# A change to a kernel

A Trainium2 kernel in raw Bass. Each change is traced through the code before it is run; then its result is given, and at the end why.

## The inputs

The reference program's inputs, by name, type and shape:

~~~text
x: float32 [4, 512, 512]
ctx_1024: float32 [4, 512, 256]
L0_attn_Wq: float32 [512, 2048]
L0_attn_bq: float32 [2048]
L0_attn_Wk: float32 [512, 128]
L0_attn_bk: float32 [128]
L0_attn_Wv: float32 [512, 128]
L0_attn_bv: float32 [128]
L0_attn_Wo: float32 [2048, 512]
L0_attn_bo: float32 [512]
L0_xattn_Wq: float32 [128, 256]
L0_xattn_bq: float32 [128]
L0_xattn_Wk: float32 [128, 256]
L0_xattn_bk: float32 [128]
L0_ffn_gate_W_packed: int32 [4096, 256]
L0_ffn_gate_scales: float32 [4096, 16]
L0_ffn_up_W_packed: int32 [4096, 256]
L0_ffn_up_scales: float32 [4096, 16]
L0_ffn_down_W_packed: int32 [512, 2048]
L0_ffn_down_scales: float32 [512, 128]
~~~

## The kernel

This version passes the check below. Parts that the changes do not touch are left out, as marked.

~~~python
from contextlib import ExitStack
import numpy as np
import concourse.bass as bass
from concourse import mybir
F32 = mybir.dt.float32
F32R = mybir.dt.float32r
I32 = mybir.dt.int32
ACT = mybir.ActivationFunctionType
ALU = mybir.AluOpType
AX = mybir.AxisListType
P = 128
EPS = 1e-5
def decoder_layer(nc, x_in, ctx_in, wq_in, bq_in, wk_in, bk_in, wv_in, bv_in, wo_in, bo_in, xwq_in, xbq_in, xwk_in,
                  xbk_in, gate_in, gate_s_in, up_in, up_s_in, down_in, down_s_in, out):
    B, S, D = x_in.shape
    C = ctx_in.shape[2]
    HD = wk_in.shape[1]
    H = wq_in.shape[1] // HD
    F = gate_in.shape[0]
    NT = S // P
    KC = D // P
    CC = C // P
    SCALE = float(1.0 / np.sqrt(np.float32(HD)))
# ... lines 24 to 31 stand in the diff
    NG = 256
    NCH = NG // P
    G = F // NG
    STEPS = G * B
    UNITS = 3 * NCH
    UNITS_AT = [[0, 2], [1, 3], [4, 5], []]
    ORDER = [u for at in UNITS_AT for u in at]
    BLK = 32
# ... lines 40 to 43 left out
    with ctx:
        def sem(name):
            return ctx.enter_context(nc.semaphore(name))
        def keep(name, shape, dt=F32):
            return ctx.enter_context(nc.sbuf_tensor(name, shape, dt))
        psum = [ctx.enter_context(nc.psum_tensor(f"bank{n}", [P, 512], F32)) for n in range(8)]
        acc = psum[0:4]
        ps_s = psum[4:6]
        ps_t = psum[6]
        ps_qv = psum[7]
        x = keep("x", [P, B * NT, D])
        ident = keep("ident", [P, P])
        neg_half = keep("neg_half", [P, NT])
        stats = keep("stats", [P, NT, 6])
        mv = keep("mv", [P, NT, 2])
# ... lines 59 to 65 stand in the diff
        wo_loaded = [sem(f"wo_loaded{n}") for n in range(2)]
        packed_loaded = [sem(f"packed_loaded{n}") for n in range(2)]
        scales_loaded = sem("scales_loaded")
        const_made = sem("const_made")
        once_mm = sem("once_mm")
        once_hi = sem("once_hi")
        once_lo = sem("once_lo")
# ... lines 73 to 76 left out
        h_ready = sem("h_ready")
# ... lines 78 to 80 left out
        item_pre = sem("item_pre")
        item_hi = sem("item_hi")
        item_lo = sem("item_lo")
# ... lines 84 to 86 left out
        l3_mm = sem("l3_mm")
        l3_hi = sem("l3_hi")
        l3_lo = sem("l3_lo")
# ... lines 90 to 103 left out
        pt_lo_made = sem("pt_lo_made")
# ... lines 105 to 112 left out
        scales_times4 = sem("scales_times4")
# ... lines 114 to 122 left out
        w_lo_made = sem("w_lo_made")
# ... lines 124 to 134 left out
        def mm3(pe, bank, w, m, start, stop):
            pe.matmul(bank, w[0], m[0], start=start, stop=False, skip_group_check=True)
            pe.matmul(bank, w[0], m[1], start=False, stop=False, skip_group_check=True)
            return pe.matmul(bank, w[1], m[0], start=False, stop=stop, skip_group_check=True)
        START = 1
# ... lines 140 to 147 left out
        def at_least_0(n):
            return max(n, 0) if isinstance(n, int) else n
        def hold(engine):
            engine.sem_inc(held, 1)
        def f32(ap):
            return ap.bitcast(F32)
# ... lines 154 to 160 left out
        def layer_norm_scale(dve, n, xt):
            dve.wait_ge(ln_rstd, n + 1)
            for t in range(NT):
                dve.tensor_scalar(hn[:, t, :], xt(t), mv[:, t, 0:1], rstd[:, t:t + 1], ALU.subtract,
                                  ALU.mult).then_inc(h_ready, 1)
        def layer_norm_rstd(pool, n):
            pool.wait_ge(ln_mv, n * NT + NT)
            hold(pool)
# ... lines 169 to 174 stand in the diff
            def pair(name, shape):
                return sb(name + "_hi", shape, F32R), sb(name + "_lo", shape, F32R)
            hT = pair("hT", [P, KC, S])
# ... lines 178 to 193 stand in the diff
            xq = pair("xq", [P, S])
# ... lines 195 to 198 left out
            wq = [pair(f"wq{n}", [P, KC, HD]) for n in range(2)]
# ... lines 200 to 205 stand in the diff
            pT = [pair(f"pT{n}", [P, NT, S]) for n in range(2)]
# ... lines 207 to 216 left out
            def last_use(b, per, h):
# ... lines 218 to 225 stand in the diff
                for i in range(2, LOOP0):
# ... lines 227 to 236 left out
            def ln_index(b, second, more=True):
                if second:
                    return b * 2 + (2 if more else 1)
                return 0 if isinstance(b, int) and b == 0 else b * 2 - 1
# ... lines 241 to 266 stand in the diff
                def iteration(b, i, par, more):
# ... lines 268 to 271 left out
                    if at_work(i, 1, H):
                        p = 1 - par
                        sp.wait_ge(wo_lo_made, last_use(b, H, i - 1))
# ... lines 275 to 283 stand in the diff
                    pipeline(sp, b, iteration, more)
# ... lines 285 to 330 left out
            def _(pe):
                start(pe, pe_started)
                pe.wait_ge(const_made, 3)
                pe.wait_ge(small_loaded, 16 * SMALL_LOADS)
                for n in range(2):
                    for c in range(CC):
                        mm = pe.transpose(ps_qv[:, (n * CC + c) * P:(n * CC + c + 1) * P],
                                          xw[:, n, c * P:(c + 1) * P], ident[:])
# ... lines 339 to 345 stand in the diff
                            mm = pe.transpose(bank[:, c * P:(c + 1) * P], hn[:, n, c * P:(c + 1) * P], ident[:])
                    elif n < KEY:
                        pe.wait_ge(ctx_loaded, b * 16 + 16)
                        for m in range(2):
                            for c in range(CC):
# ... lines 351 to 369 stand in the diff
                    mm.then_inc(item_mm, 1)
                def item_in_pipeline(b, i, n):
# ... lines 372 to 378 stand in the diff
                def queries(b, i, par, half):
# ... lines 380 to 386 stand in the diff
                            pe.wait_ge(at_lo_made, START + b * H + i - 2)
# ... lines 388 to 390 left out
                    if half:
                        mm.then_inc(q_mm, 1)
# ... lines 393 to 411 left out
                def iteration(b, i, par, more):
                    for j in range(NT):
                        if at_work(i, 2, H + 1):
# ... lines 415 to 420 left out
                            mm.then_inc(t_mm, 1)
                        if j == 0 and at_work(i, 4, H):
                            project(b, i, par, 0)
                        if j < 2 and at_work(i, 3, H):
                            h, p = i - 3, 1 - par
                            if j == 0:
# ... lines 427 to 433 stand in the diff
                                    pe.wait_ge(q_lo_made, START + b * H + i)
# ... lines 435 to 437 left out
                            if j:
                                mm.then_inc(pv_mm, 1)
# ... lines 440 to 452 left out
                def scores(b, h, p, j):
                    cross = isinstance(h, int) and h == XH
# ... lines 455 to 461 stand in the diff
                    mm3(pe, ps_s[j % 2][:], (qq[0][:, j * P:(j + 1) * P], qq[1][:, j * P:(j + 1) * P]),
                        (kk[0][:], kk[1][:]), True, True).then_inc(s_mm, 1)
                def second_layernorm(b, more):
                    for t in range(NT):
                        pe.wait_ge(h_ready, START + ln_index(b, True, more) * NT + t + 1)
# ... lines 467 to 496 left out
            @blk.scalar
# ... lines 498 to 511 stand in the diff
                        act.activation(hT[0][:, :, n * P:(n + 1) * P], bank[:].rearrange("p (c n) -> p c n", c=KC),
                                       ACT.Copy).then_inc(item_hi, 1)
                    elif n < KEY:
                        m = n - CTX
# ... lines 516 to 521 stand in the diff
                def query_hi(b, i, par):
                    act.wait_ge(q_mm, START + b * H + i + 1)
                    act.wait_ge(s_mm, START + b * TILES + at_least_0(i - 1) * NT)
# ... lines 525 to 596 left out
                def batch(b, more):
                    pipeline(act, b, iteration, more)
                    if more:
                        for n in ITEMS_AFTER:
# ... lines 601 to 615 stand in the diff
                    dve.wait_ge(item_mm, START + b * ITEMS + n + 1)
# ... lines 617 to 628 stand in the diff
                                                f32(hT[0][:, :, cols]), ALU.subtract)
                    elif n < KEY:
                        for m in range(2):
                            cols = slice((2 * (n - CTX) + m) * P, (2 * (n - CTX) + m + 1) * P)
                            ins = dve.tensor_tensor(
                                ctxT[1][:, :, cols],
                                bank[:, m * CC * P:(m + 1) * CC * P].rearrange("p (c n) -> p c n", c=CC),
                                f32(ctxT[0][:, :, cols]), ALU.subtract)
# ... lines 637 to 643 stand in the diff
                                                       op0=ALU.add, op1=ALU.subtract)
                    ins.then_inc(item_lo, 1)
# ... lines 646 to 699 left out
                def first_heads(b, before):
# ... lines 701 to 705 left out
                    for j in range(NT):
# ... lines 707 to 709 left out
                            query_lo(b, 1, 1)
# ... lines 711 to 723 stand in the diff
                    dve.wait_ge(bo_added, b * NT + NT)
# ... lines 725 to 728 left out
                    if more:
                        dve.wait_ge(item_mm, START + (b + 1) * ITEMS + LN1 + NT)
                    dve.wait_ge(att_added, b * NT + NT)
# ... lines 732 to 738 stand in the diff
                            item_lo_part(b + 1, n, ITEM_BANK[n], pre=False)
# ... lines 740 to 745 left out
        with ExitStack() as ffn:
            def sb(name, shape, dt=F32):
                return ffn.enter_context(nc.sbuf_tensor(name, shape, dt))
# ... lines 749 to 752 left out
            wu = [pair(f"wu{n}", [P, NCH, KC, P]) for n in range(2)]
# ... lines 754 to 763 stand in the diff
            dq_w = sb("dq_w", [P, 2, 512])
            bank_g, bank_u = psum[0:2], psum[2:4]
            bank_d = psum[4:6]
# ... lines 767 to 775 stand in the diff
            def unit_index(g, n):
# ... lines 777 to 794 stand in the diff
                sp.wait_ge(stored, 16 * B)
# ... lines 796 to 812 stand in the diff
                    pool.tensor_tensor(dq_g[:, r, :], dq_g[:, r, :], dq_f[:, r, :], ALU.add).then_inc(dq_sum, 1)
                    pool.wait_ge(dq_value, START + u + 1)
                    pool.wait_ge(w_mm, START + at_least_0(u - 1))
                    if k < 2 * NCH:
                        sc = (gate_s, up_s)[k // NCH][:, bass.ds(g * NCH + k % NCH, 1), :]\
                            .rearrange("p a k -> p (a k)").unsqueeze(2).to_broadcast([P, D // BLK, BLK])
                        ins = pool.tensor_tensor(dq_w[:, r, :].rearrange("p (k e) -> p k e", e=BLK),
                                                 dq_c[:, r, :].rearrange("p (k e) -> p k e", e=BLK), sc, ALU.mult)
                    else:
                        j = k - 2 * NCH
                        sc = down_s[:, :, bass.ds(g * (NG // BLK) + j * (P // BLK), P // BLK)]\
                            .unsqueeze(3).to_broadcast([P, KC, P // BLK, BLK])
                        ins = pool.tensor_tensor(
# ... lines 826 to 851 stand in the diff
                def gate_up(g, gp, b, n):
# ... lines 853 to 858 stand in the diff
                            mm = mm3(pe, bank[:], (w[0][:, n, c, :], w[1][:, n, c, :]),
                                     (h3T[0][:, c, b * S:(b + 1) * S], h3T[1][:, c, b * S:(b + 1) * S]),
                                     c == 0, c == KC - 1)
                        mm.then_inc(gu_mm, 1)
                def down(g, gp, b, t):
                    s = g * B + b
                    if t == 0:
                        pe.wait_ge(in_lo_made, START + s * NCH + NCH)
                        if b == 0:
                            pe.wait_ge(w_lo_made, START + unit_index(g, UNITS))
                    pe.wait_ge(down_added, s * NT + t + 1)
                    i = inter[b % 2]
                    for n in range(NCH):
# ... lines 872 to 883 stand in the diff
                    first, second = units_at(b, last_group)
                    if more:
# ... lines 886 to 897 stand in the diff
            def weight_place(k, gp):
# ... lines 899 to 901 left out
# ... lines 902 to 915 stand in the diff
                    act.wait_ge(dq_value, START + at_least_0(u - 1))
                    act.activation(dq_c[:, r, :], dq_f[:, r, :], ACT.Sign).then_inc(dq_sign, 1)
                def unit_hi(g, n, k, gp):
                    u, r = unit_index(g, n), n % 2
                    act.wait_ge(w_mm, START + u + 1)
                    if n == 0 and not (isinstance(g, int) and g == 0):
                        act.wait_ge(down_mm, START + (g - 1) * (B * NT))
                    act.activation(weight_place(k, gp)[0], bank_w[r][:], ACT.Copy).then_inc(w_hi_made, 1)
# ... lines 924 to 928 left out
                def elementwise_tanh(g, b, n):
                    e = (g * B + b) * NCH + n
                    act.wait_ge(z_made, e + 1)
                    act.activation(act_buf[n][:], act_buf[n][:], ACT.Tanh, scale=GELU_A * GELU_B).then_inc(tanh_made, 1)
                    act.wait_ge(v_made, START + e + 1)
# ... lines 934 to 946 stand in the diff
                    units = [] if last_group else [ORDER.index(k) for k in UNITS_AT[b]]
                    first, second = units_at(b, last_group)
                    for n, transposed in enumerate((second, first)):
                        if n < len(units):
                            unit_sign(g + 1, units[n])
                        if more:
# ... lines 953 to 974 stand in the diff
                        src = packed[:, k // NCH, (k % NCH) * 256:(k % NCH) * 256 + 256]
                        dst = dq_f[:, r, :].bitcast(I32).rearrange("p (k e) -> p k e", e=2)
                        dve.wait_ge(packed_loaded[0], g * 32 + 32)
# ... lines 978 to 996 left out
                def unit_value(g, n):
                    u, r = unit_index(g, n), n % 2
                    dve.wait_ge(dq_sum, START + u + 1)
                    dve.wait_ge(dq_sign, u + 1)
                    dve.wait_ge(dq_weight, START + at_least_0(u - 1))
                    dve.scalar_tensor_tensor(out=dq_c[:, r, :], in0=dq_c[:, r, :], scalar=-0.25, in1=dq_g[:, r, :],
                                             op0=ALU.mult, op1=ALU.add).then_inc(dq_value, 1)
                def unit_lo(g, n, k, gp):
                    u, r = unit_index(g, n), n % 2
                    dve.wait_ge(w_hi_made, u + 1)
                    hi, lo = weight_place(k, gp)
                    dve.tensor_tensor(lo, bank_w[r][:], f32(hi), ALU.subtract).then_inc(w_lo_made, 1)
# ... lines 1009 to 1027 left out
                def add_down(g, b, t):
                    s = g * B + b
# ... lines 1030 to 1057 stand in the diff
                            elementwise_v(ng, nb, n)
                        if n < len(units):
# ... lines 1060 to 1065 stand in the diff
_INS = ['x', 'ctx_1024', 'L0_attn_Wq', 'L0_attn_bq', 'L0_attn_Wk', 'L0_attn_bk', 'L0_attn_Wv', 'L0_attn_bv',
# ... lines 1067 to 1084 left out
~~~

## The check

Each version is built for the chip and then run in the instruction-level simulator with its race detector on. The run must end, and the outputs must be finite and agree with the reference within bounds. A version can fail by a data race, a semaphore race, a deadlock, NaN or inf, wrong values, a read of memory that it has not written, or a refusal by the build. The simulator fills memory that was never written with NaN and refuses most reads of bytes that still belong to an earlier tile.

## Change 1, to the kernel above

~~~diff
--- before.py
+++ after.py
@@ -24,8 +24,9 @@
     assert HD == P and S == 512 and D == S and NT == 4 and KC == 4 and H % 2 == 0
     TILES = (H + 1) * NT
     XH = H
-    LN1, CTX, KEY, VAL, XQ, XK = 0, 4, 6, 7, 8, 9
-    ITEMS = 10
+    LN1, CTX, KEY, VALT, XQ, XK, VAL = 0, 4, 6, 7, 8, 9, 10
+    ITEMS = 11
+    SPLITS = ITEMS - 1
     LAST = H + 3
     LOOP0, LOOP1 = 4, H - 2
     LNS = 2 * B
@@ -59,7 +60,11 @@
         ve = keep("ve", [P, NT])
         rstd = keep("rstd", [P, NT])
         hn = keep("hn", [P, NT, D])
-        x_loaded = sem("x_loaded")
+        packed = keep("packed", [P, 3, 512], I32)
+        gate_s = keep("gate_s", [P, F // P, D // BLK])
+        up_s = keep("up_s", [P, F // P, D // BLK])
+        down_s = keep("down_s", [P, KC, F // BLK])
+        x_loaded = [sem("x_first_loaded"), sem("x_rest_loaded")]
         small_loaded = sem("small_loaded")
         ctx_loaded = sem("ctx_loaded")
         wq_loaded = [sem(f"wq_loaded{n}") for n in range(2)]
@@ -169,6 +174,16 @@
             pool.tensor_scalar(ve[:], mv[:, :, 1], EPS, None, ALU.add).then_inc(ln_ve, 1)
             pool.wait_ge(ln_ve, n + 1)
             pool.tensor_tensor(rstd[:], ve[:], neg_half[:], ALU.pow).then_inc(ln_rstd, 1)
+        gate_dram = gate_in.rearrange("(g n p) k -> p g n k", p=P, n=NCH)
+        up_dram = up_in.rearrange("(g n p) k -> p g n k", p=P, n=NCH)
+        down_dram = down_in.rearrange("(t p) (g k) -> p g t k", p=P, k=NG // 2)
+        def load_codes(sp, g):
+            sp.dma_start(packed[:, 0, :].rearrange("p (n k) -> p n k", n=NCH), gate_dram[:, g])\
+              .then_inc(packed_loaded[0], 16)
+            sp.dma_start(packed[:, 1, :].rearrange("p (n k) -> p n k", n=NCH), up_dram[:, g])\
+              .then_inc(packed_loaded[0], 16)
+            sp.dma_start(packed[:, 2, :].rearrange("p (t k) -> p t k", t=KC), down_dram[:, g])\
+              .then_inc(packed_loaded[1], 16)
         with ExitStack() as att:
             def sb(name, shape, dt=F32):
                 return att.enter_context(nc.sbuf_tensor(name, shape, dt))
@@ -178,16 +193,14 @@
             kT = pair("kT", [P, S])
             v = pair("v", [P, NT, HD])
             kf = sb("kf", [P, S])
-            vf = sb("vf", [P, NT, HD])
-            wkv = sb("wkv", [P, 2, KC, HD])
+            vf = sb("vf", [P, S])
             wkv_p = pair("wkv", [P, 2, KC, HD])
             bq = sb("bq", [P, H])
             bk = sb("bk", [P, 1])
-            bv = sb("bv", [P, HD])
+            bv = sb("bv", [P, 1])
             bo = sb("bo", [P, D])
             xbq = sb("xbq", [P, 1])
             xbk = sb("xbk", [P, 1])
-            xw = sb("xw", [P, 2, C])
             xwT = pair("xwT", [P, 2, CC, HD])
             ctx_sb = sb("ctx_sb", [P, NT, C])
             ctxT = pair("ctxT", [P, CC, S])
@@ -200,6 +213,8 @@
             wo = [pair(f"wo{n}", [P, D]) for n in range(2)]
             q = [pair(f"q{n}", [P, S]) for n in range(2)]
             prob = sb("prob", [P, 2, NT, S])
+            wkv = prob[:, 0, 0:2, :].rearrange("p a (c d) -> p a c d", c=KC)
+            xw = prob[:, 1, 0, :].rearrange("p (a c) -> p a c", a=2)
             neg_max = sb("neg_max", [P, 2, NT])
             rsum = sb("rsum", [P, 2, NT])
             rinv = sb("rinv", [P, 2, NT])
@@ -218,8 +233,10 @@
                 return START + b * per + at_least_0(h - 1) * (per // H)
             ITEM_AT = {(H, 2): 0, (H, 3): 1, (H + 1, 2): 2, (H + 1, 3): 3, (H + 2, 0): CTX, (H + 2, 1): CTX + 1,
                        (H + 2, 2): KEY}
-            ITEMS_AFTER = (VAL, XQ, XK)
-            ITEM_BANK = [ps_qv] * 4 + [ps_s[0], ps_s[1], ps_qv, ps_qv, ps_s[0], ps_s[1]]
+            ITEMS_AFTER = (VALT, XQ, XK, VAL)
+            ITEM_BANK = [ps_qv] * 4 + [ps_s[0], ps_s[1], ps_qv, ps_qv, ps_s[0], ps_s[1], ps_t]
+            def split_count(b, n):
+                return START + b * SPLITS + (n + 1 if n < VALT else n)
             def item_at(i, j):
                 return ITEM_AT.get((i, j)) if isinstance(i, int) else None
             def pipeline(engine, b, iteration, more):
@@ -241,26 +258,26 @@
             blk = att.enter_context(nc.Block())
             @blk.sync
             def _(sp):
-                for b in range(B):
-                    sp.dma_start(x[:, b * NT:(b + 1) * NT, :], x_dram[b]).then_inc(x_loaded, 16)
-                    if b == 0:
-                        with nc.allow_non_contiguous_dma(reason="biases as columns, once"):
-                            for dst, src in (
-                                (wkv[:, 0], wk_in.rearrange("(c p) d -> p c d", p=P)),
-                                (wkv[:, 1], wv_in.rearrange("(c p) d -> p c d", p=P)),
-                                (xw[:, 0, :], xwq_in), (xw[:, 1, :], xwk_in),
-                                (bk[:], bk_in.rearrange("(p a) -> p a", a=1)),
-                                (xbq[:], xbq_in.rearrange("(p a) -> p a", a=1)),
-                                (xbk[:], xbk_in.rearrange("(p a) -> p a", a=1)),
-                                (bv[:], bv_in.partition_broadcast(P)),
-                                (bo[:], bo_in.partition_broadcast(P)),
-                            ):
-                                sp.dma_start(dst, src).then_inc(small_loaded, 16)
-                            for n in range(2):
-                                half = slice(n * H // 2, (n + 1) * H // 2)
-                                sp.dma_start(bq[:, half], bq_in.rearrange("(h d) -> d h", d=HD)[:, half])\
-                                  .then_inc(small_loaded, 16)
-                        sp.dma_start(ctx_sb[:], ctx_dram[0]).then_inc(ctx_loaded, 16)
+                def load_x(b):
+                    sp.dma_start(x[:, b * NT:(b + 1) * NT, :], x_dram[b]).then_inc(x_loaded[min(b, 1)], 16)
+                load_x(0)
+                with nc.allow_non_contiguous_dma(reason="biases as columns, once"):
+                    for dst, src in (
+                        (wkv[:, 0], wk_in.rearrange("(c p) d -> p c d", p=P)),
+                        (wkv[:, 1], wv_in.rearrange("(c p) d -> p c d", p=P)),
+                        (xw[:, 0, :], xwq_in), (xw[:, 1, :], xwk_in),
+                        (bk[:], bk_in.rearrange("(p a) -> p a", a=1)),
+                        (xbq[:], xbq_in.rearrange("(p a) -> p a", a=1)),
+                        (xbk[:], xbk_in.rearrange("(p a) -> p a", a=1)),
+                        (bv[:], bv_in.rearrange("(p a) -> p a", a=1)),
+                        (bo[:], bo_in.partition_broadcast(P)),
+                    ):
+                        sp.dma_start(dst, src).then_inc(small_loaded, 16)
+                    for n in range(2):
+                        half = slice(n * H // 2, (n + 1) * H // 2)
+                        sp.dma_start(bq[:, half], bq_in.rearrange("(h d) -> d h", d=HD)[:, half])\
+                          .then_inc(small_loaded, 16)
+                sp.dma_start(ctx_sb[:], ctx_dram[0]).then_inc(ctx_loaded, 16)
                 def load_wq(b, h, p, wrap=0):
                     sp.wait_ge(wq_lo_made, last_use(b, H, h))
                     sp.dma_start(wq_st[:, p], wq_dram[:, :, h - wrap, :]).then_inc(wq_loaded[p], 16)
@@ -275,9 +292,17 @@
                         sp.dma_start(wo_st[:, p], wo_dram[:, i - 1, :]).then_inc(wo_loaded[p], 16)
                 for i in (-2, -1):
                     iteration(0, i, i % 2, True)
+                for b in range(1, B):
+                    load_x(b)
                 for i in (0, 1):
                     iteration(0, i, i % 2, True)
                 def batch(b, more):
+                    if not more:
+                        with nc.allow_non_contiguous_dma(reason="scales"):
+                            for dst, src in ((gate_s, gate_s_in), (up_s, up_s_in), (down_s, down_s_in)):
+                                sp.dma_start(dst[:], src.rearrange("(n p) k -> p n k", p=P))\
+                                  .then_inc(scales_loaded, 16)
+                        load_codes(sp, 0)
                     if more:
                         sp.wait_ge(item_mm, START + b * ITEMS + CTX + 2)
                         sp.dma_start(ctx_sb[:], ctx_dram[b + 1]).then_inc(ctx_loaded, 16)
@@ -339,7 +364,6 @@
                 mm.then_inc(once_mm, 1)
                 pe.wait_ge(once_lo, 3)
                 def item(b, n, bank):
-                    base = START + b * ITEMS
                     if n < CTX:
                         pe.wait_ge(h_ready, START + ln_index(b, False) * NT + n + 1)
                         for c in range(KC):
@@ -351,19 +375,22 @@
                                 mm = pe.transpose(bank[:, (m * CC + c) * P:(m * CC + c + 1) * P],
                                                   ctx_sb[:, 2 * (n - CTX) + m, c * P:(c + 1) * P], ident[:])
                     elif n == KEY:
-                        pe.wait_ge(item_lo, base + LN1 + NT)
+                        pe.wait_ge(item_lo, split_count(b, LN1 + NT - 1))
                         for c in range(KC):
                             mm = mm3(pe, bank[:], (wkv_p[0][:, 0, c, :], wkv_p[1][:, 0, c, :]),
                                      (hT[0][:, c, :], hT[1][:, c, :]), c == 0, c == KC - 1)
+                    elif n == VALT:
+                        pe.wait_ge(item_pre, START + b * 2 + 1)
+                        for c in range(KC):
+                            mm = mm3(pe, bank[:], (wkv_p[0][:, 1, c, :], wkv_p[1][:, 1, c, :]),
+                                     (hT[0][:, c, :], hT[1][:, c, :]), c == 0, c == KC - 1)
                     elif n == VAL:
-                        pe.wait_ge(item_lo, base + KEY + 1)
+                        pe.wait_ge(item_pre, START + b * 2 + 2)
+                        pe.wait_ge(pt_lo_made, START + b * TILES)
                         for t in range(NT):
-                            for c in range(KC):
-                                mm = mm3(pe, bank[:, t * P:(t + 1) * P],
-                                         (hT[0][:, c, t * P:(t + 1) * P], hT[1][:, c, t * P:(t + 1) * P]),
-                                         (wkv_p[0][:, 1, c, :], wkv_p[1][:, 1, c, :]), c == 0, c == KC - 1)
+                            mm = pe.transpose(bank[:, t * P:(t + 1) * P], vf[:, t * P:(t + 1) * P], ident[:])
                     else:
-                        pe.wait_ge(item_lo, base + CTX + 2)
+                        pe.wait_ge(item_lo, split_count(b, CTX + 1))
                         for c in range(CC):
                             mm = mm3(pe, bank[:], (xwT[0][:, n - XQ, c, :], xwT[1][:, n - XQ, c, :]),
                                      (ctxT[0][:, c, :], ctxT[1][:, c, :]), c == 0, c == CC - 1)
@@ -372,7 +399,7 @@
                     if n in (0, 2, KEY):
                         pe.wait_ge(at_lo_made, START + b * H + i - 2)
                     elif n in (1, 3):
-                        pe.wait_ge(item_lo, START + (b + 1) * ITEMS + n)
+                        pe.wait_ge(item_lo, split_count(b + 1, n - 1))
                     elif n in (CTX, CTX + 1):
                         pe.wait_ge(exp_made, START + tiles_before(b, XH, 3 + n - CTX))
                     item(b + 1, n, ITEM_BANK[n])
@@ -380,7 +407,7 @@
                     if half == 0:
                         pe.wait_ge(wq_lo_made, START + b * H + i + 1)
                         if isinstance(i, int) and i == 0:
-                            pe.wait_ge(item_lo, START + b * ITEMS + VAL + 1)
+                            pe.wait_ge(item_pre, START + b * 2 + 2)
                         elif isinstance(i, int) and i < 3:
                             pe.wait_ge(q_lo_made, START + b * H + i)
                         else:
@@ -427,7 +454,7 @@
                                 pe.wait_ge(pt_lo_made, START + tiles_before(b, h, NT))
                                 if isinstance(i, int) and i > H:
                                     if more:
-                                        pe.wait_ge(item_lo, START + (b + 1) * ITEMS + 2 * (i - H))
+                                        pe.wait_ge(item_lo, split_count(b + 1, 2 * (i - H) - 1))
                                     else:
                                         pe.wait_ge(at_lo_made, START + b * H + h)
                                 else:
@@ -455,7 +482,7 @@
                     if j == 0 and not cross:
                         pe.wait_ge(q_lo_made, START + b * H + h + 1)
                     if isinstance(h, int) and h == 0:
-                        pe.wait_ge(item_lo, START + b * ITEMS + ITEMS)
+                        pe.wait_ge(item_lo, split_count(b, VAL))
                     if j > 1 or not (isinstance(h, int) and h == 0):
                         pe.wait_ge(exp_made, START - 1 + tiles_before(b, h, j))
                     qq, kk = (xq, xk) if cross else (q[p], kT)
@@ -498,14 +525,15 @@
             def _(act):
                 start(act, act_started)
                 act.wait_ge(small_loaded, 16 * SMALL_LOADS)
-                act.activation(wkv_p[0][:], wkv[:], ACT.Copy).then_inc(once_hi, 1)
+                act.activation(wkv_p[0][:], wkv, ACT.Copy).then_inc(once_hi, 1)
                 act.wait_ge(once_mm, 1)
                 act.activation(xwT[0][:].rearrange("p a c d -> p (a c d)"), ps_qv[:], ACT.Copy).then_inc(once_hi, 1)
                 def item_hi_part(b, n, bank):
-                    if n in (KEY, VAL):
-                        act.wait_ge(item_pre, START + b * 2 + n - KEY + 1)
-                        act.activation(*((kT[0][:], kf[:]) if n == KEY else (v[0][:], vf[:])), ACT.Copy)\
-                           .then_inc(item_hi, 1)
+                    if n == VALT:
+                        return
+                    if n == KEY:
+                        act.wait_ge(item_pre, START + b * 2 + 1)
+                        act.activation(kT[0][:], kf[:], ACT.Copy).then_inc(item_hi, 1)
                         return
                     act.wait_ge(item_mm, START + b * ITEMS + n + 1)
                     if n < CTX:
@@ -516,6 +544,8 @@
                         act.activation(ctxT[0][:, :, 2 * m * P:(2 * m + 2) * P].rearrange("p c (m n) -> p m c n", m=2),
                                        bank[:].rearrange("p (m c n) -> p m c n", m=2, c=CC), ACT.Copy)\
                            .then_inc(item_hi, 1)
+                    elif n == VAL:
+                        act.activation(v[0][:].rearrange("p t d -> p (t d)"), bank[:], ACT.Copy).then_inc(item_hi, 1)
                     else:
                         dst, bias = ((xq, xbq), (xk, xbk))[n - XQ]
                         act.activation(dst[0][:], bank[:], ACT.Identity, bias=bias[:]).then_inc(item_hi, 1)
@@ -601,15 +631,15 @@
                             item_hi_part(b + 1, n, ITEM_BANK[n])
                         first_heads(b + 1, True)
                     else:
+                        act.wait_ge(scales_loaded, 48)
+                        for s in (gate_s, up_s, down_s):
+                            act.activation(s[:], s[:], ACT.Copy, scale=4.0).then_inc(scales_times4, 1)
                         second_layernorm_hi(b)
                 batches(act, batch)
             @blk.vector
             def _(dve):
                 start(dve, dve_started)
                 dve.memset(f32(zeros[:]), 0.0).then_inc(once_lo, 1)
-                dve.wait_ge(once_hi, 1)
-                dve.tensor_tensor(wkv_p[1][:], wkv[:], f32(wkv_p[0][:]), ALU.subtract).then_inc(once_lo, 1)
-                dve.wait_ge(x_loaded, 16 * B)
                 def x_tile(b):
                     return lambda t: x[:, b * NT + t, :]
                 def item_pre_part(b, n, bank):
@@ -617,12 +647,13 @@
                     if n == KEY:
                         dve.tensor_scalar(kf[:], bank[:], bk[:], SCALE, ALU.add, ALU.mult).then_inc(item_pre, 1)
                     else:
-                        dve.tensor_tensor(vf[:], bank[:].rearrange("p (t n) -> p t n", t=NT),
-                                          bv[:].unsqueeze(1).to_broadcast([P, NT, HD]), ALU.add).then_inc(item_pre, 1)
+                        dve.tensor_scalar(vf[:], bank[:], bv[:], None, ALU.add).then_inc(item_pre, 1)
                 def item_lo_part(b, n, bank, pre=True):
-                    if pre and n in (KEY, VAL):
+                    if pre and n in (KEY, VALT):
                         item_pre_part(b, n, bank)
-                    dve.wait_ge(item_hi, START + b * ITEMS + n + 1)
+                    if n == VALT:
+                        return
+                    dve.wait_ge(item_hi, split_count(b, n))
                     if n < CTX:
                         cols = slice(n * P, (n + 1) * P)
                         ins = dve.tensor_tensor(hT[1][:, :, cols], bank[:].rearrange("p (c n) -> p c n", c=KC),
@@ -637,7 +668,8 @@
                     elif n == KEY:
                         ins = dve.tensor_tensor(kT[1][:], kf[:], f32(kT[0][:]), ALU.subtract)
                     elif n == VAL:
-                        ins = dve.tensor_tensor(v[1][:], vf[:], f32(v[0][:]), ALU.subtract)
+                        ins = dve.tensor_tensor(v[1][:].rearrange("p t d -> p (t d)"), bank[:],
+                                                f32(v[0][:]).rearrange("p t d -> p (t d)"), ALU.subtract)
                     else:
                         dst, bias = ((xq, xbq), (xk, xbk))[n - XQ]
                         ins = dve.scalar_tensor_tensor(out=dst[1][:], in0=bank[:], scalar=bias[:], in1=f32(dst[0][:]),
@@ -711,13 +743,17 @@
                         minus_max(b, 0, 0, j)
                         if before and j < 2:
                             add_cross(b - 1, 2 + j)
+                dve.wait_ge(x_loaded[0], 16)
                 layer_norm_stats(dve, 0, x_tile(0))
+                dve.wait_ge(once_hi, 1)
+                dve.tensor_tensor(wkv_p[1][:], wkv, f32(wkv_p[0][:]), ALU.subtract).then_inc(once_lo, 1)
                 layer_norm_scale(dve, 0, x_tile(0))
                 dve.wait_ge(once_hi, 2)
                 dve.tensor_tensor(xwT[1][:].rearrange("p a c d -> p (a c d)"), ps_qv[:],
                                   f32(xwT[0][:].rearrange("p a c d -> p (a c d)")), ALU.subtract).then_inc(once_lo, 1)
                 for n in range(ITEMS):
                     item_lo_part(0, n, acc[n] if n < CTX else ITEM_BANK[n])
+                dve.wait_ge(x_loaded[1], 16 * (B - 1))
                 first_heads(0, False)
                 def batch(b, more):
                     pipeline(dve, b, iteration, more)
@@ -732,7 +768,7 @@
                     hold(dve)
                     layer_norm_stats(dve, ln_index(b, True, more), x_tile(b))
                     if more:
-                        item_pre_part(b + 1, VAL, ITEM_BANK[VAL])
+                        item_pre_part(b + 1, VALT, ITEM_BANK[VALT])
                     layer_norm_scale(dve, ln_index(b, True, more), x_tile(b))
                     if more:
                         for n in ITEMS_AFTER:
@@ -754,10 +790,6 @@
             wd = [pair(f"wd{n}", [P, NCH, D]) for n in range(2)]
             inter = [pair(f"inter{n}", [P, NCH, S]) for n in range(2)]
             act_buf = [sb(f"act_buf{n}", [P, S]) for n in range(NCH)]
-            packed = sb("packed", [P, 3, 512], I32)
-            gate_s = sb("gate_s", [P, F // P, D // BLK])
-            up_s = sb("up_s", [P, F // P, D // BLK])
-            down_s = sb("down_s", [P, KC, F // BLK])
             dq_f = sb("dq_f", [P, 2, 512])
             dq_g = sb("dq_g", [P, 2, 512])
             dq_c = sb("dq_c", [P, 2, 512])
@@ -767,9 +799,6 @@
             bank_w = psum[6:8]
             CODE_MASK = np.int32(np.uint32(0x81C00000).view(np.int32)).item()
             CODE_EXP = 0x3E000000
-            gate_dram = gate_in.rearrange("(g n p) k -> p g n k", p=P, n=NCH)
-            up_dram = up_in.rearrange("(g n p) k -> p g n k", p=P, n=NCH)
-            down_dram = down_in.rearrange("(t p) (g k) -> p g t k", p=P, k=NG // 2)
             out_dram = out.rearrange("b (t p) n -> b p t n", p=P)
             GELU_A, GELU_B = 0.7978845608028654, 0.044715
             blk = ffn.enter_context(nc.Block())
@@ -777,18 +806,9 @@
                 return g * UNITS + n
             @blk.sync
             def _(sp):
-                with nc.allow_non_contiguous_dma(reason="scales"):
-                    sp.dma_start(gate_s[:], gate_s_in.rearrange("(n p) k -> p n k", p=P)).then_inc(scales_loaded, 16)
-                    sp.dma_start(up_s[:], up_s_in.rearrange("(n p) k -> p n k", p=P)).then_inc(scales_loaded, 16)
-                    sp.dma_start(down_s[:], down_s_in.rearrange("(t p) k -> p t k", p=P)).then_inc(scales_loaded, 16)
-                with sp.Fori(0, G) as g:
+                with sp.Fori(1, G) as g:
                     sp.wait_ge(dq_shift, START + g * (2 * UNITS))
-                    sp.dma_start(packed[:, 0, :].rearrange("p (n k) -> p n k", n=NCH), gate_dram[:, g])\
-                      .then_inc(packed_loaded[0], 16)
-                    sp.dma_start(packed[:, 1, :].rearrange("p (n k) -> p n k", n=NCH), up_dram[:, g])\
-                      .then_inc(packed_loaded[0], 16)
-                    sp.dma_start(packed[:, 2, :].rearrange("p (t k) -> p t k", t=KC), down_dram[:, g])\
-                      .then_inc(packed_loaded[1], 16)
+                    load_codes(sp, g)
                 for b in range(B):
                     sp.wait_ge(down_added, 2 + (G - 1) * B * NT + (b + 1) * NT)
                     sp.dma_start(out_dram[b], x[:, b * NT:(b + 1) * NT, :]).then_inc(stored, 16)
@@ -796,17 +816,21 @@
             def units_at(b, last_group):
                 made = [[] if last_group else [ORDER.index(k) for k in at] for at in UNITS_AT]
                 return (made[b][0] if made[b] else None), (made[b - 1][1] if b and made[b - 1] else None)
+            def units_before(b):
+                return sum(u is not None for k in range(b) for u in units_at(k, False)) + \
+                    (units_at(b, False)[1] is not None)
             def substeps(emit, engine):
+                for b in range(B):
+                    emit(0, 0, b, True, False)
                 with engine.Fori(0, G // 2 - 1) as n:
                     for k in range(2 * B):
-                        emit(n * 2 + k // B, k // B, k % B, False)
-                for k in range(2 * B):
-                    emit(G - 2 + k // B, k // B, k % B, k // B == 1)
+                        emit(n * 2 + (1 + k // B), 1 - k // B, k % B, False, False)
+                for b in range(B):
+                    emit(G - 1, 1, b, False, True)
+            AHEAD = 2
+            l3_bank = (bank_g[1], bank_u[1], bank_d[0], bank_d[1])
             @blk.gpsimd
             def _(pool):
-                with pool.Fori(0, B) as b:
-                    layer_norm_rstd(pool, b + LNS)
-                pool.wait_ge(scales_times4, 3)
                 def unit(g, n, k):
                     u, r = unit_index(g, n), n % 2
                     pool.wait_ge(dq_clamp, u + 1)
@@ -826,26 +850,37 @@
                             dq_w[:, r, :].rearrange("p (t k e) -> p t k e", t=KC, e=BLK),
                             dq_c[:, r, :].rearrange("p (t k e) -> p t k e", t=KC, e=BLK), sc, ALU.mult)
                     ins.then_inc(dq_weight, 1)
+                layer_norm_rstd(pool, LNS)
+                pool.wait_ge(scales_times4, 3)
                 for n, k in enumerate(ORDER):
+                    if n == 2:
+                        layer_norm_rstd(pool, LNS + 1)
                     unit(0, n, k)
-                def emit(g, gp, b, last_group):
+                def emit(g, gp, b, first_group, last_group):
+                    if first_group and b + AHEAD < B:
+                        layer_norm_rstd(pool, LNS + b + AHEAD)
                     if not last_group:
                         for k in UNITS_AT[b]:
                             unit(g + 1, ORDER.index(k), k)
                 substeps(emit, pool)
             @blk.tensor
             def _(pe):
-                with pe.Fori(0, B) as b:
-                    for t in range(NT):
-                        pe.wait_ge(h_ready, START + (b + LNS) * NT + t + 1)
+                def l3_tile(b, t, bank):
+                    pe.wait_ge(h_ready, START + (b + LNS) * NT + t + 1)
+                    if b < AHEAD:
                         pe.wait_ge(l3_lo, START + b * NT)
-                        for c in range(KC):
-                            mm = pe.transpose(acc[t][:, c * P:(c + 1) * P], hn[:, t, c * P:(c + 1) * P], ident[:])
-                        mm.then_inc(l3_mm, 1)
-                def unit(g, n):
+                    else:
+                        pe.wait_ge(l3_lo, START + b * NT + at_least_0(t - 1))
+                        pe.wait_ge(w_lo_made, START + UNITS + units_before(b - AHEAD))
+                    for c in range(KC):
+                        mm = pe.transpose(bank[:, c * P:(c + 1) * P], hn[:, t, c * P:(c + 1) * P], ident[:])
+                    mm.then_inc(l3_mm, 1)
+                def unit(g, n, after_l3=0):
                     u, r = unit_index(g, n), n % 2
                     pe.wait_ge(dq_weight, START + u + 1)
                     pe.wait_ge(w_lo_made, START + at_least_0(u - 1))
+                    if after_l3:
+                        pe.wait_ge(l3_lo, START + after_l3)
                     for c in range(KC):
                         mm = pe.transpose(bank_w[r][:, c * P:(c + 1) * P], dq_w[:, r, c * P:(c + 1) * P], ident[:])
                     mm.then_inc(w_mm, 1)
@@ -853,6 +888,8 @@
                     s = g * B + b
                     if b == 0:
                         pe.wait_ge(w_lo_made, START + unit_index(g, 2 * (n + 1)))
+                    if isinstance(g, int) and g == 0:
+                        pe.wait_ge(l3_lo, START + (b + 1 + (n if b == 0 else 0)) * NT)
                     pe.wait_ge(v_made, START + at_least_0((s - 1) * NCH + n + 1))
                     for w, bank in ((wg[gp], bank_g[n]), (wu[gp], bank_u[n])):
                         for c in range(KC):
@@ -872,12 +909,18 @@
                         mm = mm3(pe, bank_d[t % 2][:], (i[0][:, n, t * P:(t + 1) * P], i[1][:, n, t * P:(t + 1) * P]),
                                  (wd[gp][0][:, n, :], wd[gp][1][:, n, :]), n == 0, n == NCH - 1)
                     mm.then_inc(down_mm, 1)
-                for n in range(UNITS):
+                for t in range(NT):
+                    l3_tile(0, t, l3_bank[t])
+                for n in range(NCH):
+                    unit(0, 2 * n)
+                    unit(0, 2 * n + 1)
+                    gate_up(0, 0, 0, n)
+                    if n == 0:
+                        for t in range(NT):
+                            l3_tile(1, t, l3_bank[t])
+                for n in range(2 * NCH, UNITS):
                     unit(0, n)
-                pe.wait_ge(l3_lo, START + B * NT)
-                for n in range(NCH):
-                    gate_up(0, 0, 0, n)
-                def emit(g, gp, b, last_group):
+                def emit(g, gp, b, first_group, last_group):
                     nb = (b + 1) % B
                     ng, ngp = (g, gp) if nb else (g + 1, 1 - gp)
                     more = nb or not last_group
@@ -886,12 +929,19 @@
                         gate_up(ng, ngp, nb, 0)
                     if second is not None:
                         unit(g + 1, second)
+                    ln = first_group and b + AHEAD < B
+                    for t in range(2):
+                        if ln:
+                            l3_tile(b + AHEAD, t, bank_w[t])
                     down(g, gp, b, 0)
                     down(g, gp, b, 1)
+                    for t in range(2, NT):
+                        if ln:
+                            l3_tile(b + AHEAD, t, bank_w[t % 2])
                     if more:
                         gate_up(ng, ngp, nb, 1)
                     if first is not None:
-                        unit(g + 1, first)
+                        unit(g + 1, first, (b + AHEAD + 1) * NT if ln else 0)
                     down(g, gp, b, 2)
                     down(g, gp, b, 3)
                 substeps(emit, pe)
@@ -902,14 +952,10 @@
                 return [w[:, k - 2 * NCH, :] for w in pairs]
             @blk.scalar
             def _(act):
-                act.wait_ge(scales_loaded, 48)
-                for s in (gate_s, up_s, down_s):
-                    act.activation(s[:], s[:], ACT.Copy, scale=4.0).then_inc(scales_times4, 1)
-                with act.Fori(0, B) as b:
-                    for t in range(NT):
-                        act.wait_ge(l3_mm, START + b * NT + t + 1)
-                        act.activation(h3T[0][:, :, bass.ds(b * S + t * P, P)],
-                                       acc[t][:].rearrange("p (c n) -> p c n", c=KC), ACT.Copy).then_inc(l3_hi, 1)
+                def l3_hi_tile(b, t, bank):
+                    act.wait_ge(l3_mm, START + b * NT + t + 1)
+                    act.activation(h3T[0][:, :, b * S + t * P:b * S + (t + 1) * P],
+                                   bank[:].rearrange("p (c n) -> p c n", c=KC), ACT.Copy).then_inc(l3_hi, 1)
                 def unit_sign(g, n):
                     u, r = unit_index(g, n), n % 2
                     act.wait_ge(dq_bits, u + 1)
@@ -934,13 +980,24 @@
                     if n == 0:
                         act.wait_ge(down_mm, START + at_least_0((g * B + b - 1) * NT))
                     act.activation(inter[b % 2][0][:, n, :], act_buf[n][:], ACT.Copy).then_inc(in_hi_made, 1)
-                for n, k in enumerate(ORDER):
-                    unit_sign(0, n)
-                    unit_hi(0, n, k, 0)
+                unit_sign(0, 0)
+                for t in range(NT):
+                    if t == 2:
+                        unit_sign(0, 1)
+                    l3_hi_tile(0, t, l3_bank[t])
                 for n in range(NCH):
+                    unit_hi(0, 2 * n, ORDER[2 * n], 0)
+                    unit_sign(0, 2 * n + 2)
+                    unit_hi(0, 2 * n + 1, ORDER[2 * n + 1], 0)
+                    unit_sign(0, 2 * n + 3)
                     elementwise_sq(0, 0, n)
+                    if n == 0:
+                        for t in range(NT):
+                            l3_hi_tile(1, t, l3_bank[t])
                     elementwise_tanh(0, 0, n)
-                def emit(g, gp, b, last_group):
+                for n in range(2 * NCH, UNITS):
+                    unit_hi(0, n, ORDER[n], 0)
+                def emit(g, gp, b, first_group, last_group):
                     nb = (b + 1) % B
                     ng = g if nb else g + 1
                     more = nb or not last_group
@@ -953,22 +1010,29 @@
                             elementwise_sq(ng, nb, n)
                         if transposed is not None:
                             unit_hi(g + 1, transposed, ORDER[transposed], 1 - gp)
+                        ln = first_group and b + AHEAD < B and n == 0
+                        for t in range(2):
+                            if ln:
+                                l3_hi_tile(b + AHEAD, t, bank_w[t])
                         if more:
                             elementwise_tanh(ng, nb, n)
+                        for t in range(2, NT):
+                            if ln:
+                                l3_hi_tile(b + AHEAD, t, bank_w[t % 2])
                 substeps(emit, act)
             @blk.vector
             def _(dve):
                 dve.sem_inc(down_added, 2)
-                with dve.Fori(0, B) as b:
+                def l3_stats(b):
                     layer_norm_stats(dve, b + LNS, lambda t: x[:, b * NT + t, :])
+                def l3_scale(b):
                     dve.wait_ge(l3_mm, START + b * NT)
                     layer_norm_scale(dve, b + LNS, lambda t: x[:, b * NT + t, :])
-                    for t in range(NT):
-                        dve.wait_ge(l3_hi, START + b * NT + t + 1)
-                        dve.tensor_tensor(h3T[1][:, :, bass.ds(b * S + t * P, P)],
-                                          acc[t][:].rearrange("p (c n) -> p c n", c=KC),
-                                          f32(h3T[0][:, :, bass.ds(b * S + t * P, P)]), ALU.subtract)\
-                           .then_inc(l3_lo, 1)
+                def l3_lo_tile(b, t, bank):
+                    dve.wait_ge(l3_hi, START + b * NT + t + 1)
+                    cols = slice(b * S + t * P, b * S + (t + 1) * P)
+                    dve.tensor_tensor(h3T[1][:, :, cols], bank[:].rearrange("p (c n) -> p c n", c=KC),
+                                      f32(h3T[0][:, :, cols]), ALU.subtract).then_inc(l3_lo, 1)
                 def unit_codes(g, n, k):
                     u, r = unit_index(g, n), n % 2
                     if k < 2 * NCH:
@@ -1030,28 +1094,57 @@
                     dve.wait_ge(down_mm, START + s * NT + t + 1)
                     xt = x[:, b * NT + t, :]
                     dve.tensor_tensor(xt, bank_d[t % 2][:], xt, ALU.add).then_inc(down_added, 1)
-                for n, k in enumerate(ORDER):
-                    unit_codes(0, n, k)
+                def codes_and_clamp(n):
+                    unit_codes(0, n, ORDER[n])
                     unit_clamp(0, n)
-                    unit_value(0, n)
-                    unit_lo(0, n, k, 0)
+                l3_stats(0)
+                codes_and_clamp(0)
+                l3_scale(0)
+                codes_and_clamp(1)
+                unit_value(0, 0)
+                for t in range(NT):
+                    l3_lo_tile(0, t, l3_bank[t])
+                    if t == 1:
+                        unit_value(0, 1)
+                l3_stats(1)
                 for n in range(NCH):
+                    unit_lo(0, 2 * n, ORDER[2 * n], 0)
+                    codes_and_clamp(2 * n + 2)
+                    unit_lo(0, 2 * n + 1, ORDER[2 * n + 1], 0)
+                    codes_and_clamp(2 * n + 3)
+                    unit_value(0, 2 * n + 2)
+                    if n == 0:
+                        l3_scale(1)
+                    unit_value(0, 2 * n + 3)
                     elementwise_z(0, 0, n)
+                    if n == 0:
+                        for t in range(NT):
+                            l3_lo_tile(1, t, l3_bank[t])
                     elementwise_v(0, 0, n)
                     elementwise_lo(0, 0, n)
-                def emit(g, gp, b, last_group):
+                for n in range(2 * NCH, UNITS):
+                    unit_lo(0, n, ORDER[n], 0)
+                def emit(g, gp, b, first_group, last_group):
                     nb = (b + 1) % B
                     ng = g if nb else g + 1
                     more = nb or not last_group
                     units = [] if last_group else [ORDER.index(k) for k in UNITS_AT[b]]
                     first, second = units_at(b, last_group)
+                    if first_group and b + AHEAD < B:
+                        l3_stats(b + AHEAD)
                     for n, transposed in enumerate((second, first)):
+                        ln = first_group and b + AHEAD < B and n == 0
                         if n < len(units):
                             unit_codes(g + 1, units[n], ORDER[units[n]])
+                        if ln:
+                            l3_scale(b + AHEAD)
                         if more:
                             elementwise_z(ng, nb, n)
                         if transposed is not None:
                             unit_lo(g + 1, transposed, ORDER[transposed], 1 - gp)
+                        for t in range(2):
+                            if ln:
+                                l3_lo_tile(b + AHEAD, t, bank_w[t])
                         if n < len(units):
                             unit_clamp(g + 1, units[n])
                         if more:
@@ -1060,6 +1153,9 @@
                             unit_value(g + 1, units[n])
                         if more:
                             elementwise_lo(ng, nb, n)
+                        for t in range(2, NT):
+                            if ln:
+                                l3_lo_tile(b + AHEAD, t, bank_w[t % 2])
                         add_down(g, b, 2 * n)
                         add_down(g, b, 2 * n + 1)
                 substeps(emit, dve)
~~~

### Trace

1. Hunks in order.
- Constants: VAL splits into VALT=7 and VAL=10; ITEMS 10→11, SPLITS=10.
- `packed`, `gate_s`, `up_s`, `down_s` become kernel-long; `x_loaded` becomes two semaphores.
- The DRAM views and `load_codes` move up.
- `vf` becomes [P, S], `bv` [P, 1]; `wkv` and `xw` become views of `prob`.
- ITEM_BANK gains `ps_t`; `split_count` appears.
- SP: x loads of batches 1.. come later; scales and group 0 codes load in the last batch.
- PE/ACT/DVE: VALT computes V^T in `ps_qv`, VAL transposes it into `ps_t`; waits on `item_lo`, `item_hi`, `item_pre` are renumbered.
- ACT multiplies the scales by 4 in attention.
- FFN: LN3 is unrolled and interleaved on psum[1], [3], [4], [5], then `bank_w`; group 0 is peeled from `substeps`.

2. Item numbers. All 11 items increment `item_mm`; VALT makes no hi/lo split. `split_count(b,n)` gives n+1 for 0..6, then 8, 9, 10 for XQ, XK, VAL. XQ is the eighth split, VAL the tenth, so a batch consumes exactly SPLITS=10. `split_count(b + 1, n - 1)` equals (b+1)*10+n, and `2 * (i - H) - 1` gives 2(i-H), the old figures on the new base. ITEM_BANK has 4+7=11 entries. The numbering agrees.

3. V's mathematics. VALT uses V weights [128, d] as stationary and hT [128, 512] as moving, giving [d, s]. `bv` as a [P, 1] column is added per partition d, and HD == P. VAL transposes each 128 columns to [s, d], which matches `v[p, t, d]`. The lo part has one PSUM input and one SBUF input, within the Trainium skill's limit of one PSUM tensor input on the Vector engine.

4. Is `ps_qv` reused too early? VALT waits `item_pre` START+2b+1, the increment of the KEY read. Query i=0 waits START+2b+2, the VALT read. DVE alone reads that bank for these two items, since ACT reads `kf` and returns for VALT. Closed.

5. Is `ps_t` free for VAL and after it? VAL waits `pt_lo_made` START+b*TILES, all probability tiles of batch b-1. Afterwards head 0's scores wait `split_count(b, VAL)` on PE, and its probability transposes need those scores. Whether `second_layernorm` touches `ps_t` is in left-out lines, and no verdict rests on it. `vf` is rewritten only after `item_mm` counts the next VALT, which PE completes after the earlier VAL; the Trainium skill says matmuls start and complete in program order.

6. Could the item chain lock? Batch 0: KEY, `item_pre` 1, VALT, `item_pre` 2, VAL; DVE gives `item_pre` 2 before its XQ wait, and ACT skips VALT. Later batches: DVE does `item_pre_part(b + 1, VALT, ...)` before `layer_norm_scale` and before the loop over ITEMS_AFTER. VAL's two waits need only that and pipeline work already issued. The order of PE's own tail is left out.

7. The aliases. `wkv` is [P, 2, 4, 128] over 1024 elements; `xw` is [P, 2, 256] over 512 others. Their readers are ACT, DVE and PE. Does `exp` overwrite `wkv` while DVE reads? DVE's subtraction increments `once_lo`; PE waits `once_lo` 3 before any score. `xw` is read by PE itself before `once_mm`. DVE gets `small_loaded` through `once_hi` from ACT. The loads still number 9+2.

8. x loading. DVE waits `x_loaded[0]` 16 before LN 0, and `x_loaded[1]` 16*(B-1), the full total, before `first_heads(0, False)`. SP reaches those loads after iterations -2 and -1, whose `last_use` figures for heads 0 and 1 are START. No circular wait shows.

9. Scales and codes. ACT waits `scales_loaded` 48, all three DMAs; pool waits `scales_times4` 3. Group 0 codes give `packed_loaded[0]`=32, which DVE waits for; group 1 is loaded after `dq_shift` START+12, when all six units have been unpacked. UNITS_AT has four entries, so B=4 fits them. Space in attention: `packed` adds 6144 bytes, the three scale tensors depend on F, and 4096+2048+508 go. Several tensors are not visible, so the total cannot be formed; a small growth remains as a risk.

10. FFN prologue. LN0 tiles go to psum[1], [3], [4], [5]; `gate_up(0,0,0,0)` writes psum[0], [2] after `l3_lo` START+4. LN1 tiles wait START+4, and `gate_up(0,0,0,1)`, writing psum[1], [3], waits START+(0+1+1)*4=START+8. `down` first writes `bank_d` after that. DVE order: stats 0, codes 0, scale 0, codes 1, value 0, lo tiles 0-1, value 1, lo tiles 2-3, stats 1. Value 1 needs sign 1, which ACT issues after hi tiles 0 and 1, so it comes. Pool does rstd 0, units 0 and 1, rstd 1; `w_mm` START+0 holds neither unit. Scale 1 follows value 2, whose sum pool gives after rstd 1, and stats 1 precedes it. No cycle.

11. Does `unit_sign(0, 2)` overwrite `dq_c[0]` while pool still multiplies unit 0? The wait on `dq_value` alone would not say so. But `unit_hi(0, 0)` precedes it on ACT and waits `w_mm` START+1; PE's transpose had waited `dq_weight`. Signs 3, 4, 5 follow hi 1, 2, 3 alike, and signs 6, 7 follow hi 4, 5. `codes_and_clamp(2)` follows value 0, which waited for ACT's and pool's reads of `dq_f`. The suspicion closes.

12. Peeled loop. Group 0 has gp 0; the loop gives groups 2n+1 with gp 1 and 2n+2 with gp 0, n < G/2-1; the last is G-1 with gp 1. Each group occurs once. Group 2's first unit waits `down_mm` START+16, all of group 0.

13. LN2 in emit 0: `units_before(0)`=0, so PE waits `w_lo_made` START+6 and both `bank_w` are free. Tile 2 waits `l3_lo` START+9, tile 3 START+10, each the lo read of the same bank. Unit 0 of group 1 waits START+12. Emit 1: second is unit 1, `units_before(1)`=1+1=2, START+8; DVE's `unit_lo` for it precedes the LN3 lo tiles. `gate_up` of batch 2 waits START+12, batch 3 START+16.

14. Emit 0 across engines: PE's tiles 2, 3 follow `down(0,0,0,0)` and `down(0,0,0,1)`, which need `down_added` 1 and 2, given by `dve.sem_inc(down_added, 2)`, and `in_lo_made` START+2 from the prologue. ACT does hi 0, 1, tanh, hi 2, 3; DVE does z before lo 0, 1, then v, lo, lo 2, 3. Tanh has z, v has tanh, tile 2 has lo 0. In emit 1 pool reaches rstd after unit 1, which needs `w_mm` START+6. Nothing waits backward.

15. `hn` is overwritten after `l3_mm` START+b*NT. LN2 reads x[2] in emit 0 and LN3 reads x[3] in emit 1, before `add_down` of those batches. `mv` is rewritten after the preceding scale on DVE.

16. No fault is found. The riskiest new access is LN3's use of `bank_w` between dequantised units, closed by `pe.wait_ge(w_lo_made, START + UNITS + units_before(b - AHEAD))` and `if after_l3:` with its `l3_lo` wait. What remains is attention SBUF space, with `ps_t` use in unseen lines behind it. The forecast is a pass.

Verdict before the run: it passes the check (chance of passing: 80 in 100).

### Result

The version passed the check.

## Why change 1 passed

A near version failed with a semaphore race:

~~~text
SemaphoreRace: SP (I-69) increments semaphore 100:x_loaded from 16 to 32 and is not ordered after DVE (I-3707)'s wait for it >= 16, which can be met by SP (I-52) (incremented it to 16) and also by this update: on hardware the wait may pass after either.
~~~

From that version to this one:

~~~diff
--- before.py
+++ after.py
@@ -65,5 +65,5 @@
         up_s = keep("up_s", [P, F // P, D // BLK])
         down_s = keep("down_s", [P, KC, F // BLK])
-        x_loaded = sem("x_loaded")
+        x_loaded = [sem("x_first_loaded"), sem("x_rest_loaded")]
         small_loaded = sem("small_loaded")
         ctx_loaded = sem("ctx_loaded")
@@ -260,5 +260,5 @@
             def _(sp):
                 def load_x(b):
-                    sp.dma_start(x[:, b * NT:(b + 1) * NT, :], x_dram[b]).then_inc(x_loaded, 16)
+                    sp.dma_start(x[:, b * NT:(b + 1) * NT, :], x_dram[b]).then_inc(x_loaded[min(b, 1)], 16)
                 load_x(0)
                 with nc.allow_non_contiguous_dma(reason="biases as columns, once"):
@@ -744,5 +744,5 @@
                         if before and j < 2:
                             add_cross(b - 1, 2 + j)
-                dve.wait_ge(x_loaded, 16)
+                dve.wait_ge(x_loaded[0], 16)
                 layer_norm_stats(dve, 0, x_tile(0))
                 dve.wait_ge(once_hi, 1)
@@ -754,5 +754,5 @@
                 for n in range(ITEMS):
                     item_lo_part(0, n, acc[n] if n < CTX else ITEM_BANK[n])
-                dve.wait_ge(x_loaded, 16 * B)
+                dve.wait_ge(x_loaded[1], 16 * (B - 1))
                 first_heads(0, False)
                 def batch(b, more):
~~~

The place most easily broken is the early start of layer norm 0. The old code issued every batch's load on one semaphore and DVE waited once for `16 * B`, the full total, which only all the loads together can meet. The change lets DVE begin after batch 0 alone, while SP issues the loads of batches 1 onward later with nothing that orders them after DVE's wait or after batch 0's increment.

The near version kept a single `x_loaded`. Its message names the pair: SP (I-69) raises `x_loaded` from 16 to 32 and is not ordered after DVE (I-3707)'s wait for 16, which I-52's increment can also meet. The differing lines make that wait `dve.wait_ge(x_loaded, 16)`.

Here `x_loaded[min(b, 1)]` sends batch 0's only increment to `x_loaded[0]`, so `dve.wait_ge(x_loaded[0], 16)` has one possible source. The other B-1 loads go to `x_loaded[1]`, and `16 * (B - 1)` is again a full total. The rule comes from the message. The Trainium skill's DMA page supports it: two DMAs in flight on one semaphore can pass a partial count early, since each count is made of up to 16 engines' increments.

On a chip. No chip run of this version is shown, and a pass in the simulator leaves that open.

The trace in hindsight. The forecast was right. Step 8 decided it: one increment for `x_loaded[0]` and the full total for `x_loaded[1]`; it did not say why one shared semaphore would fail. Step 16 ranked the `bank_w` reuse as riskiest instead.

Step 11 is right in "signs 6, 7 follow hi 4, 5" if 6 and 7 are counted by `unit_index`, across groups: ACT's prologue issues `unit_sign(0, 2 * n + 2)` and `unit_sign(0, 2 * n + 3)` for n = 0 and 1, so only signs 0 to 5 of group 0 exist; the next are group 1's units 0 and 1, and these do follow hi 4 and 5.

Steps 5, 6 and 9 left doubts on unseen lines: `ps_t` in `second_layernorm`, PE's tail and attention space. The pass settles them for the simulator and build.

To carry over. When one wait for the total of several DMA loads is split so that work starts after the first load, check that each partial wait has its own semaphore, or that later increments are ordered after the wait or after the increments that it counts.
